# A change to a kernel

A Trainium2 kernel in raw Bass. Each change is traced through the code before it is run; then its result is given, and at the end why.

## The inputs

From the reference program:

~~~python
kernel_name = 'mk_xattn_ffn_d1_seqx_r8_068f8f'
~~~

The reference program's inputs, by name, type and shape:

~~~text
x: float32 [8, 128, 512]
ctx_4096: float32 [8, 128, 512]
L0_xattn_Wq: float32 [512, 4096]
L0_xattn_Wk: float32 [512, 512]
L0_xattn_Wv: float32 [512, 512]
L0_xattn_Wo: float32 [4096, 512]
L0_ffn_w_gate: float32 [1376, 512]
L0_ffn_w_up: float32 [1376, 512]
L0_ffn_w_down: float32 [512, 1376]
~~~

## The kernel

This version passes the check below. Parts that the changes do not touch are left out, as marked.

~~~python
from contextlib import ExitStack
import concourse.bass as bass
from concourse import mybir
F32 = mybir.dt.float32
F16 = mybir.dt.float16
I32 = mybir.dt.int32
ALU = mybir.AluOpType
ACT = mybir.ActivationFunctionType
AX = mybir.AxisListType
P = 128
B, T, H = 8, 128, 512
TOK = B * T
HC = H // P
NG, GH, D = 4, 8, 128
FF = 1376
FT = -(-FF // P)
BLK = 32
QUADS = 16
UNITS = 3 * FT
X_SCALE = 2.0 ** 6
W_SCALE = 2.0 ** 10
QKV_SCALE = 2.0 ** 6
P_SCALE = 2.0 ** 12
PROJ_OUT = QKV_SCALE / (X_SCALE * W_SCALE)
HEAD_OUT = QKV_SCALE / (P_SCALE * QKV_SCALE)
WO_OUT = 1.0 / (QKV_SCALE * W_SCALE)
SCORE = float(D) ** -0.5 / QKV_SCALE ** 2
QMAX = 65535.0
ROUND1 = 1.5 * 2.0 ** 23
SIG_STEPS = 65536.0
WMAX = 7.0
KB = 256
LATE = 12
P_ACT = range(5, 10)
OQ_AT = (0, 5, FT)
X2_AT = {12: (0, 1), 13: (2, 3), 14: (4, 5), 15: (6,)}
def last(g):
    return isinstance(g, int) and g == NG - 1
def build(nc, x, ctx_t, wq, wk, wv, wo, w_units, w_ready, out):
    stack = ExitStack()
    with stack:
        arena = stack.enter_context(nc.sbuf_tensor("arena", [P, 204 * KB], F32))
        def f32(kb, n):
            return arena[:, kb * KB:kb * KB + n]
        def f16(kb, n):
            return arena[:, kb * KB:kb * KB + n // 2].bitcast(F16)
        def small(name, shape, dt=F32):
            return stack.enter_context(nc.sbuf_tensor(name, shape, dt))
        def sem(name):
            return stack.enter_context(nc.semaphore(name))
# ... lines 51 to 53 left out
        wq_s = f16(96, 8192).rearrange("p (r c n) -> p r c n", r=2, c=HC)
        wo_s = f16(112, 16384).rearrange("p (b r h n) -> p b r h n", b=2, r=2, h=GH)
        q_s = f16(144, 8192).rearrange("p (b r h t) -> p b r h t", b=2, r=2, h=GH)
        p_s = f32(160, 1024).rearrange("p (h t) -> p h t", h=4)
        pt_s = f16(164, 2048).rearrange("p (r c t) -> p r c t", r=2, c=2)
        o_s = f16(168, 1024).rearrange("p (r t) -> p r t", r=2)
        wq_raw = f32(170, 1024).rearrange("p (s c n) -> p s c n", s=2, c=HC)
        wo_raw = f32(174, 1024).rearrange("p (s n) -> p s n", s=2)
# ... lines 62 to 66 left out
        xln = f32(144, 4096).rearrange("p (b h) -> p b h", b=B)
        wkv_raw = f32(96, 4096).rearrange("p (m c n) -> p m c n", m=2, c=HC)
        wkv_s = f16(128, 8192).rearrange("p (m r c n) -> p m r c n", m=2, r=2, c=HC)
        wgu = f16(0, 2 * FT * 1024).rearrange("p (u r n) -> p u r n", u=2 * FT, r=2)
        xln2 = f32(48, 4096).rearrange("p (b h) -> p b h", b=B)
        x2t = f32(80, 4096).rearrange("p (c t) -> p c t", c=HC)
        xq = f16(44, 8192).rearrange("p (r c t) -> p r c t", r=2, c=HC)
        up = f32(60, FT * TOK).rearrange("p (t n) -> p t n", t=FT)
        gate = f32(104, FT * TOK).rearrange("p (t n) -> p t n", t=FT)
        oq = f16(104, 2 * FT * TOK).rearrange("p (r t n) -> p r t n", r=2, t=FT)
# ... lines 77 to 79 left out
        ident = small("ident", [P, P])
        warm = small("warm", [P, 512], F16)
        nraw = small("nraw", [P, 4])
        nmax = small("nmax", [P, 4])
        psums = small("psums", [P, 4])
        rsum = small("rsum", [P, 4])
        mhalf = small("mhalf", [P, B])
        bn = small("bn", [P, B, 6])
        mv = small("mv", [P, B, 2])
# ... lines 89 to 98 left out
        worst_all = small("worst_all", [P, 2, 2])
        qc = small("qc", [P, 5, 12])
        QX, QG, QU, QP, QO = range(5)
        banks = [stack.enter_context(nc.psum_tensor(f"bank{i}", [P, 512], F32)) for i in range(8)]
        SC, TR, OB, YB, QB, WB = 0, 2, 4, 5, 6, 7
        ctx_loaded = [sem(f"ctx_loaded{c}") for c in range(HC + 1)]
        wk_loaded = [sem(f"wk_loaded{c}") for c in range(HC)]
        wv_loaded, x_loaded = sem("wv_loaded"), sem("x_loaded")
# ... lines 107 to 109 left out
        wg_loaded, wu_loaded, wd_loaded = sem("wg_loaded"), sem("wu_loaded"), sem("wd_loaded")
# ... lines 111 to 118 left out
        wq_hi, wq_lo, wo_hi, wo_lo = sem("wq_hi"), sem("wq_lo"), sem("wo_hi"), sem("wo_lo")
        pool_passed, sp_passed, nraw_out = sem("pool_passed"), sem("sp_passed"), sem("nraw_out")
        sc_mm, max_out, exp_out, rsum_out, norm_out = (sem(n) for n in ("sc_mm", "max_out", "exp_out", "rsum_out", "norm_out"))
        tr_mm, pt_hi, tr_free = sem("tr_mm"), sem("pt_hi"), sem("tr_free")
        pv_mm, o_hi, o_lo = sem("pv_mm"), sem("o_hi"), sem("o_lo")
        wo_mm, y_add = sem("wo_mm"), sem("y_add")
        q_mm, q_hi, q_lo = sem("q_mm"), sem("q_hi"), sem("q_lo")
# ... lines 126 to 147 left out
        ready_d = w_ready.rearrange("u p n -> p u n")
        block = stack.enter_context(nc.Block())
        @block.sync
        def _(sp):
# ... lines 152 to 157 left out
            def load_wq(g, j):
                n = g * GH + j
                if not (isinstance(g, int) and g == 0 and j < 2):
                    sp.wait_ge(wq_lo, n - 1)
                    sp.sem_inc(sp_passed, 1)
                sp.dma_start(wq_raw[:, j % 2], wq_d[:, :, bass.ds(n * D, D)]).then_inc(wq_loaded[j % 2], 16)
# ... lines 164 to 173 left out
            def load_unit(g, k):
                sp.wait_ge(w_norm, g * FT + k + 1)
                sp.sem_inc(sp_passed, 1)
                sp.dma_start(f_raw, units_d[:, bass.ds(g * FT + k, 1), :].rearrange("p a n -> p (a n)")).then_inc(f_loaded, 16)
            def store_unit(g, k):
                sp.wait_ge(w_lo, g * FT + k + 2)
                sp.sem_inc(sp_passed, 1)
                sp.dma_start(ready_d[:, bass.ds(g * FT + k, 1), :].rearrange("p a n -> p (a n)"),
                             f_out[:, k % 2].rearrange("p r n -> p (r n)")).then_inc(w_stored[k % 2], 16)
            for s in w_stored:
                sp.sem_inc(s, 16)
            with sp.Fori(0, NG - 1) as g:
                load_unit(g, 0)
                for k in range(QUADS):
                    if k < GH:
                        load_wo(g + 1, k)
                    if k == 7:
                        load_wq(g + 1, 0)
                        load_wq(g + 1, 1)
                    if 9 <= k <= 11:
                        load_wq(g + 1, 2 * (k - 8))
                        load_wq(g + 1, 2 * (k - 8) + 1)
                    if 1 <= k <= FT:
                        store_unit(g, k - 1)
                    if k < FT - 1:
                        load_unit(g, k + 1)
            for j, s in enumerate(w_stored):
                sp.wait_ge(s, 16 + 16 * (NG - 1) * ((FT + 1 - j) // 2))
            sp.wait_ge(pv_mm, 2 * QUADS + 1)
            wgu_flat = wgu.rearrange("p u r n -> p u (r n)")
            sp.dma_start(wgu_flat[:, 0:FT], ready_d[:, 0:FT]).then_inc(wg_loaded, 16)
            sp.dma_start(wgu_flat[:, FT:2 * FT], ready_d[:, FT:2 * FT]).then_inc(wu_loaded, 16)
            sp.wait_ge(wo_mm, NG * QUADS + 1)
            sp.dma_start(wd_s.rearrange("p u r n -> p u (r n)"), ready_d[:, 2 * FT:UNITS]).then_inc(wd_loaded, 16)
            for b in range(B):
                sp.wait_ge(y_ready, b + 5)
                sp.dma_start(out_d[:, b, :], y[:, b, :]).then_inc(stored, 16)
            sp.wait_ge(stored, 16 * B)
        @block.tensor
        def _(pe):
# ... lines 214 to 269 left out
            def q_head(bank, h, pair, k):
                return three(banks[bank][:, (h % 2) * 256:(h % 2) * 256 + 256],
                             lambda r, c: wq_s[:, r, c, h * D:(h + 1) * D],
                             lambda r, c: src_t[:, 5, r, c, pair * 256:(pair + 1) * 256], HC)
            def scores(g, k, extra=0):
                t = g * QUADS + k
                if k % 4 < 2:
                    pe.wait_ge(q_lo, t + 2 + k % 4)
                b, hq, buf = k // 2, k % 2, (k // 4) % 2
                for j in range(2):
                    if not (isinstance(g, int) and g == 0 and k == 0):
                        pe.wait_ge(exp_out, 4 * t - 2 + 2 * j)
                    for hh in (2 * j, 2 * j + 1):
                        h = hq * 4 + hh
                        o = banks[SC + j][:, (hh % 2) * 256:(hh % 2) * 256 + 256].rearrange("p (u t) -> p u t", u=2)
                        for n, (i, r) in enumerate(((0, 0), (0, 1), (1, 0))):
                            mm = nc.tensor.matmul(o, q_s[:, buf, i, h, (b % 2) * P:(b % 2) * P + P],
                                                  kv5[:, g + 1, r, :, b * P:(b + 1) * P], start=n == 0, stop=n == 2)
                    mm.then_inc(sc_mm, 1)
            def transpose_p(g, k):
                t = g * QUADS + k
                pe.wait_ge(norm_out, t + 1)
                for c in range(2):
                    pe.wait_ge(tr_free, 2 * t + c + 1)
                    for hh in range(4):
                        mm = nc.tensor.transpose(banks[TR + c][:, hh * P:(hh + 1) * P], p_s[:, hh, c * P:(c + 1) * P], ident[:, :])
                    mm.then_inc(tr_mm, 1)
            def head_out(g, k):
                t, b = g * QUADS + k, k // 2
                for c in range(2):
                    pe.wait_ge(tr_free, 2 * t + c + 3)
                    for n, (i, r) in enumerate(((0, 0), (0, 1), (1, 0))):
                        mm = nc.tensor.matmul(banks[OB][:, :], kv[:, g + 1, 2 + i, (c * B + b) * P:(c * B + b + 1) * P],
                                              pt_s[:, r, c, :], start=c == 0 and n == 0, stop=c == 1 and n == 2)
                mm.then_inc(pv_mm, 1)
            def project(g, k):
                t, b, hq = g * QUADS + k, k // 2, k % 2
                if k == 0:
                    pe.wait_ge(wo_lo, g * GH + GH)
                if hq == 0:
                    pe.wait_ge(y_add, g * B + b + 1)
                par = g % 2
                pe.wait_ge(o_hi, t + 1)
                for hh in range(4):
                    for r in range(2):
                        nc.tensor.matmul(banks[YB][:, :], o_s[:, 0, hh * P:(hh + 1) * P], wo_s[:, par, r, hq * 4 + hh, :],
                                         start=hq == 0 and hh == 0 and r == 0, stop=False)
                pe.wait_ge(o_lo, t + 1)
                for hh in range(4):
                    mm = nc.tensor.matmul(banks[YB][:, :], o_s[:, 1, hh * P:(hh + 1) * P], wo_s[:, par, 0, hq * 4 + hh, :],
                                          start=False, stop=hq == 1 and hh == 3)
                mm.then_inc(wo_mm, 1)
# ... lines 322 to 328 left out
            def transpose_x2(b):
                pe.wait_ge(ln2_out, b + 1)
                if b >= 2:
                    pe.wait_ge(x2_copied, b - 1)
                for c in range(HC):
                    mm = nc.tensor.transpose(banks[QB + b % 2][:, c * P:(c + 1) * P], xln2[:, b, c * P:(c + 1) * P], ident[:, :])
                mm.then_inc(x2_mm, 1)
            def step(g, k):
                t = g * QUADS + k
                scores(*((g, k + 1) if k < QUADS - 1 else (g + 1, 0)))
                transpose_p(g, k)
                if not last(g) and 1 <= k <= FT:
                    transpose_w(g, k - 1)
                pair = (k // 4 + 1) % 4
                if k >= 12:
                    pe.wait_ge(wq_lo, g * GH + GH + 2 * (k % 4) + 2)
                pe.wait_ge(q_lo, t + 4)
                q_head(QB, 2 * (k % 4), pair, k)
                head_out(g, k)
                q_head(QB, 2 * (k % 4) + 1, pair, k).then_inc(q_mm, 1)
                project(g, k)
            def late_step(k):
                if k < QUADS - 1:
                    scores(NG - 1, k + 1)
                transpose_p(NG - 1, k)
                for b in X2_AT[k]:
                    transpose_x2(b)
                if k > LATE:
                    project(NG - 1, k - 1)
                head_out(NG - 1, k)
            for f in range(4):
                if f == 3:
                    pe.wait_ge(kv_free, 36)
                    scores(0, 0)
                pe.wait_ge(wq_lo, 2 * f + 2)
                if f == 0:
                    pe.wait_ge(xt_free, 12)
                if f >= 2:
                    pe.wait_ge(q_lo, f - 1)
                q_head(QB + f % 2, 2 * f, 0, 0)
                q_head(QB + f % 2, 2 * f + 1, 0, 0).then_inc(q_mm, 1)
            with pe.Fori(0, NG - 1) as g:
                for k in range(QUADS):
                    step(g, k)
# ... lines 373 to 380 left out
            def ffn_part(m, th, t, c):
                for n, (i, j) in enumerate(((0, 0), (0, 1), (1, 0))):
                    mm = nc.tensor.matmul(banks[t % 4][:, :], wgu[:, m * FT + t, i, c * P:(c + 1) * P],
                                          xq[:, j, c, bass.ds(th * 512, 512)],
                                          start=c == 0 and n == 0, stop=c == HC - 1 and n == 2)
                return mm
            def ffn_tiles(m, th, first, mm_sem, free_sem):
                for t in range(first, FT):
                    pe.wait_ge(free_sem, th * FT + t + 1)
                    for c in range(HC):
                        mm = ffn_part(m, th, t, c)
                    mm.then_inc(mm_sem, 1)
            pe.wait_ge(wg_loaded, 16)
            for c in range(HC):
                pe.wait_ge(xq_lo, c + 1)
                for t in range(3):
# ... lines 397 to 404 left out
            for c in range(HC):
                pe.wait_ge(xq_lo, HC + c + 1)
                mm = ffn_part(0, 1, 0, c)
            mm.then_inc(g_mm, 1)
            ffn_tiles(0, 1, 1, g_mm, g_free)
            pe.wait_ge(wu_loaded, 16)
            for t in range(4):
                pe.wait_ge(g_free, 2 * FT + min(t, 2) + 1)
                for c in range(HC):
# ... lines 414 to 433 left out
        def _(act):
            def hi(dst, src, scale):
                return nc.scalar.activation(dst, src, ACT.Copy, scale=scale)
# ... lines 437 to 445 left out
            def wo_part(g, j):
                act.wait_ge(wo_loaded[j % 2], g * (16 * GH // 2) + 16 * (j // 2 + 1))
                hi(wo_s[:, g % 2, 0, j, :], wo_raw[:, j % 2], W_SCALE).then_inc(wo_hi, 1)
# ... lines 449 to 471 left out
            with act.Fori(0, 2) as i:
                for j in range(4):
                    v_hi(i * 4 + 24 + j + 1, i * 512 + (B + j) * P, j)
                    act.wait_ge(wo_loaded[j % 2], i * 32 + 16 * (j // 2 + 1))
                    hi(wo_s[:, 0, 0, bass.ds(i * 4 + j, 1), :].rearrange("p a n -> p (a n)"), wo_raw[:, j % 2], W_SCALE).then_inc(wo_hi, 1)
            def q_part(f, buf, head, bank):
                act.wait_ge(q_mm, f + 1)
                hi(q_s[:, buf, 0, head:head + 2, :], banks[bank][:, :].rearrange("p (h t) -> p h t", h=2), PROJ_OUT).then_inc(q_hi, 1)
            def exps(t):
                act.wait_ge(tr_mm, 2 * t)
                for hh in range(4):
                    act.wait_ge(max_out, 2 * t + hh // 2 + 1)
                    nc.scalar.activation(p_s[:, hh, :], banks[SC + hh // 2][:, (hh % 2) * 256:(hh % 2) * 256 + 256], ACT.Exp,
                                             bias=nmax[:, hh:hh + 1], scale=SCORE, accum_out=psums[:, hh:hh + 1]).then_inc(exp_out, 1)
            def unit_hi(g, k):
                v = g * FT + k
                act.wait_ge(w_mm, v + 2)
                act.wait_ge(w_stored[k % 2], (g * ((FT + 1 - k % 2) // 2) + k // 2 + 1) * 16)
                hi(f_out[:, k % 2, 0], banks[WB][:, :], W_SCALE).then_inc(w_hi, 1)
            def step(g, k):
                t = g * QUADS + k
                final, late = last(g), last(g) and k >= LATE
                for c in range(2):
                    act.wait_ge(tr_mm, 2 * t + c + 1)
                    hi(pt_s[:, 0, c, :], banks[TR + c][:, :], 1.0).then_inc(pt_hi, 1)
                if not (final and k == QUADS - 1):
                    exps(t + 1)
                if late:
                    for b in X2_AT[k]:
                        copy_x2(b)
                if not final and 1 <= k <= FT:
                    unit_hi(g, k - 1)
                act.wait_ge(pv_mm, t + 1)
                act.wait_ge(wo_mm, t + 1)
                hi(o_s[:, 0, :], banks[OB][:, :], HEAD_OUT).then_inc(o_hi, 1)
                if not late:
                    q_part(t + 4, (k // 4 + 1) % 2, 2 * (k % 4), QB)
                if not final and 1 <= k <= GH:
                    wo_part(g + 1, k - 1)
            def copy_x2(b):
                act.wait_ge(x2_mm, b + 1)
                nc.scalar.activation(x2t[:, :, b * P:(b + 1) * P], banks[QB + b % 2][:, :].rearrange("p (c t) -> p c t", c=HC),
                                     ACT.Copy, scale=1.0).then_inc(x2_copied, 1)
            for f in range(4):
                if f == 3:
                    exps(0)
                q_part(f, 0, 2 * f, QB + f % 2)
            with act.Fori(0, NG - 1) as g:
                for k in range(QUADS):
                    step(g, k)
# ... lines 522 to 584 left out
        def _(dve):
            def lo(dst, src, part, scale):
                return nc.vector.scalar_tensor_tensor(out=dst, in0=src, scalar=scale, in1=part, op0=ALU.mult, op1=ALU.subtract)
# ... lines 588 to 591 left out
                dve.wait_ge(dve_chain, chained[0])
            dve.sem_inc(kv_free, 4)
            dve.sem_inc(xt_free, 4)
            dve.sem_inc(tr_free, 2)
            dve.sem_inc(y_add, 1)
            dve.sem_inc(w_lo, 1)
            dve.sem_inc(g_free, 3)
# ... lines 599 to 652 left out
            def q_part(f, buf, head, bank):
                dve.wait_ge(q_hi, f + 1)
                lo(q_s[:, buf, 1, head:head + 2, :], banks[bank][:, :].rearrange("p (h t) -> p h t", h=2),
                   q_s[:, buf, 0, head:head + 2, :], PROJ_OUT).then_inc(q_lo, 1)
            def maxima(t):
                for j in range(2):
                    dve.wait_ge(sc_mm, 2 * t + j + 1)
                    nc.vector.tensor_reduce(nraw[:, 2 * j:2 * j + 2], banks[SC + j][:, :].rearrange("p (h t) -> p h t", h=2),
                                            AX.X, ALU.max, negate=True).then_inc(nraw_out, 1)
                for j in range(2):
                    dve.wait_ge(nraw_out, 2 * t + j + 1)
                    nc.vector.tensor_scalar(nmax[:, 2 * j:2 * j + 2], nraw[:, 2 * j:2 * j + 2], SCORE, None, ALU.mult).then_inc(max_out, 1)
            def reciprocals(t):
                dve.wait_ge(exp_out, 4 * t + 4)
                nc.vector.reciprocal(rsum[:, :], psums[:, :]).then_inc(rsum_out, 1)
            def unit_scales(g, k):
                v, s = g * FT + k, k % 2
                dve.wait_ge(f_loaded, (v + 1) * 16)
                dve.wait_ge(w_dq, v + 1 if k == 0 else v)
                nc.vector.tensor_reduce(amax[:, s, :], f_raw.rearrange("p (n k) -> p n k", k=BLK), AX.X, ALU.max,
                                        apply_absolute_value=True).then_inc(amax_out, 1)
                dve.wait_ge(amax_out, v + 1)
                nc.vector.tensor_scalar(wscale[:, s, :], amax[:, s, :], 1.0 / WMAX, 1e-12, ALU.mult, ALU.max).then_inc(wscale_fl, 1)
                dve.wait_ge(wscale_fl, v + 1)
                nc.vector.reciprocal(winv[:, s, :], wscale[:, s, :]).then_inc(wscale_out, 1)
# ... lines 678 to 683 left out
            def unit_lo(g, k):
                dve.wait_ge(w_hi, g * FT + k + 1)
                lo(f_out[:, k % 2, 1], banks[WB][:, :], f_out[:, k % 2, 0], W_SCALE).then_inc(w_lo, 1)
# ... lines 687 to 689 left out
            def ln2_stats(b):
                dve.wait_ge(y_add, (NG - 1) * B + b + 2)
                nc.vector.bn_stats(bn[:, b, :], y[:, b, :]).then_inc(ln2_stat, 1)
                dve.wait_ge(ln2_stat, b + 1)
                nc.vector.bn_aggr(mv[:, b, :], bn[:, b, :]).then_inc(ln2_mv, 1)
                dve.wait_ge(ln2_mv, b + 1)
                nc.vector.tensor_scalar(veps[:, b:b + 1], mv[:, b, 1:2], 1e-5, None, ALU.add).then_inc(ln2_var, 1)
                if b == B - 1:
                    y_extremes(b)
            def ln2_apply(b):
                dve.wait_ge(ln2_rstd, b + 1)
                nc.vector.tensor_scalar(xln2[:, b, :], y[:, b, :], mv[:, b, 0:1], rstd[:, b:b + 1], ALU.subtract, ALU.mult).then_inc(ln2_out, 1)
                if b < B - 1:
                    y_extremes(b)
                dve.wait_ge(y_ext_out, b + 1)
                nc.vector.tensor_scalar(stats[:, QX, :, b], y_ext[:, b, :], mv[:, b, 0:1], rstd[:, b:b + 1],
                                        ALU.subtract, ALU.mult).then_inc(x2_stat, 1)
            def add_y(b, t):
                dve.wait_ge(wo_mm, t + 2)
                nc.vector.scalar_tensor_tensor(out=y[:, b, :], in0=banks[YB][:, :], scalar=WO_OUT, in1=y[:, b, :],
                                               op0=ALU.mult, op1=ALU.add).then_inc(y_add, 1)
            def step(g, k):
                t = g * QUADS + k
                final, late = last(g), last(g) and k >= LATE
                if not (final and k == QUADS - 1):
                    maxima(t + 1)
                for c in range(2):
                    dve.wait_ge(pt_hi, 2 * t + c + 1)
                    lo(pt_s[:, 1, c, :], banks[TR + c][:, :], pt_s[:, 0, c, :], 1.0).then_inc(tr_free, 1)
                if not final and k < FT:
                    unit_scales(g, k)
                if not (final and k == QUADS - 1):
                    reciprocals(t + 1)
                if not final and 1 <= k <= FT:
                    unit_lo(g, k - 1)
                if late and k > LATE and k % 2 == 0:
                    add_y(k // 2 - 1, t - 1)
                if final and k >= 2 and k % 2 == 0:
                    ln2_stats(k // 2 - 1)
                dve.wait_ge(o_hi, t + 1)
                lo(o_s[:, 1, :], banks[OB][:, :], o_s[:, 0, :], HEAD_OUT).then_inc(o_lo, 1)
                if not final and k < FT:
                    unit_round(g, k)
                if not late:
                    q_part(t + 4, (k // 4 + 1) % 2, 2 * (k % 4), QB)
                if not final:
                    if 1 <= k <= GH:
                        j = k - 1
                        dve.wait_ge(wo_hi, g * GH + GH + j + 1)
                        par = (g + 1) % 2
                        lo(wo_s[:, par, 1, j, :], wo_raw[:, j % 2], wo_s[:, par, 0, j, :], W_SCALE).then_inc(wo_lo, 1)
                    if 9 <= k <= 12:
                        for j in (2 * (k - 9), 2 * (k - 9) + 1):
                            dve.wait_ge(wq_hi, g * GH + GH + j + 1)
                            lo(wq_s[:, 1, :, j * D:(j + 1) * D], wq_raw[:, j % 2], wq_s[:, 0, :, j * D:(j + 1) * D],
                               W_SCALE).then_inc(wq_lo, 1)
                if final and k >= 2 and k % 2 == 0:
                    ln2_apply(k // 2 - 1)
                if k % 2 and not late:
                    add_y(k // 2, t)
            for f in range(4):
                if f == 3:
                    maxima(0)
                    reciprocals(0)
                q_part(f, 0, 2 * f, QB + f % 2)
            with dve.Fori(0, NG - 1) as g:
                for k in range(QUADS):
                    step(g, k)
            for k in range(QUADS):
                step(NG - 1, k)
            add_y(B - 1, NG * QUADS - 1)
            ln2_stats(B - 1)
            ln2_apply(B - 1)
            def quantisers(number, tensors):
# ... lines 764 to 898 left out
        def _(pool):
# ... lines 900 to 902 left out
            nc.gpsimd.affine_select(out=ident[:, :], in_=ident[:, :], compare_op=ALU.not_equal, fill=1.0, base=0,
                                    pattern=[[-1, P]], channel_multiplier=1).then_inc(ident_set, 1)
            pool.wait_ge(mhalf_set, 1)
            pool.wait_ge(ln_var, 1)
            nc.gpsimd.tensor_tensor(rstd[:, :], veps[:, :], mhalf[:, :], ALU.pow).then_inc(ln_rstd, 1)
            def normalise(t):
                pool.wait_ge(rsum_out, t + 1)
                pool.sem_inc(pool_passed, 1)
                for hh in range(4):
                    last = nc.gpsimd.tensor_scalar(p_s[:, hh, :], p_s[:, hh, :], rsum[:, hh:hh + 1], P_SCALE, ALU.mult, ALU.mult)
                last.then_inc(norm_out, 1)
            def blocks(ap):
                return ap.rearrange("p (n k) -> p n k", k=BLK)
            def spread(scales):
                return scales.unsqueeze(2).to_broadcast([P, H // BLK, BLK])
            def unit_normalise(g, k):
                v, s = g * FT + k, k % 2
                pool.wait_ge(wscale_out, v + 1)
                pool.wait_ge(w_mm, v + 1 if k == 0 else v)
                nc.gpsimd.tensor_tensor(blocks(f_w[:, s, :]), blocks(f_raw), spread(winv[:, s, :]), ALU.mult).then_inc(w_norm, 1)
            def unit_dequantise(g, k):
                v, w = g * FT + k, blocks(f_w[:, k % 2, :])
                pool.wait_ge(w_round, v + 1)
                nc.gpsimd.tensor_tensor(w, w, spread(wscale[:, k % 2, :]), ALU.mult).then_inc(w_dq, 1)
            def ln2_root(b):
                pool.wait_ge(ln2_var, b + 1)
                nc.gpsimd.tensor_tensor(rstd[:, b:b + 1], veps[:, b:b + 1], mhalf[:, b:b + 1], ALU.pow).then_inc(ln2_rstd, 1)
            def step(g, k):
                t, final = g * QUADS + k, last(g)
                if not final and 9 <= k <= 12:
                    pool.wait_ge(q_mm, t + 4)
                    for j in (2 * (k - 9), 2 * (k - 9) + 1):
                        pool.wait_ge(wq_loaded[j % 2], g * (16 * GH // 2) + 16 * GH // 2 + 16 * (j // 2 + 1))
                        pool.sem_inc(pool_passed, 1)
                        nc.gpsimd.tensor_scalar(wq_s[:, 0, :, j * D:(j + 1) * D], wq_raw[:, j % 2], W_SCALE, 1.0,
                                                ALU.mult, ALU.mult).then_inc(wq_hi, 1)
                if not final and k < FT:
                    unit_normalise(g, k)
                if not (final and k == QUADS - 1):
                    normalise(t + 1)
                if not final and k < FT:
                    unit_dequantise(g, k)
                if final and k >= 2 and k % 2 == 0:
                    ln2_root(k // 2 - 1)
            pool.sem_inc(w_norm, 1)
            pool.sem_inc(w_dq, 1)
            normalise(0)
            with pool.Fori(0, NG - 1) as g:
                for k in range(QUADS):
                    step(g, k)
# ... lines 953 to 971 left out
def kernel(**inputs):
# ... lines 973 to 994 left out
    for name, a in laid_out.items():
        arrays[f"in_{name}"] = _np.ascontiguousarray(a)
        args.append(nc.dram_tensor(f"in_{name}", a.shape, _mybir.dt.from_np(a.dtype), kind="ExternalInput").ap())
    args.append(nc.dram_tensor("w_ready", (UNITS, P, 2 * H), F16, kind="Internal").ap())
    args.append(nc.dram_tensor("out_0", (B, T, H), F32, kind="ExternalOutput").ap())
# ... lines 1000 to 1003 left out
~~~

## The check

Each version is built for the chip and then run in the instruction-level simulator with its race detector on. The run must end, and the outputs must be finite and agree with the reference within bounds. A version can fail by a data race, a semaphore race, a deadlock, NaN or inf, wrong values, a read of memory that it has not written, or a refusal by the build. The simulator fills memory that was never written with NaN and refuses most reads of bytes that still belong to an earlier tile. The race detector takes semaphore waits and drains, with what follows from them, as order. Queue order serves between TensorE's matmuls and transposes, except in the row-tile case below; on another engine it does not order a compute instruction's write after an earlier compute instruction's read, whatever the distance. It also counts as data races, when nothing orders them, two engines on one PSUM bank and 32-partition quadrant, reads included; two matmuls from different row tiles of one tiling mode into one bank and quadrant; and two Pool instructions in which different Q7 cores both read or both write the same 16 partitions, the cores being counted from each operand's start partition. A wait on an engine's compute instruction covers its earlier compute instructions. Most reads of SBUF or PSUM bytes last written under another tensor's name are refused, padding included.

## Change 1, to the kernel above

~~~diff
--- before.py
+++ after.py
@@ -30,7 +30,9 @@
 SIG_STEPS = 65536.0
 WMAX = 7.0
 KB = 256
-LATE = 12
+AHEAD = 2
+Q_AHEAD = 6
+LATE = QUADS - Q_AHEAD
 P_ACT = range(5, 10)
 OQ_AT = (0, 5, FT)
 X2_AT = {12: (0, 1), 13: (2, 3), 14: (4, 5), 15: (6,)}
@@ -54,8 +56,9 @@
         wq_s = f16(96, 8192).rearrange("p (r c n) -> p r c n", r=2, c=HC)
         wo_s = f16(112, 16384).rearrange("p (b r h n) -> p b r h n", b=2, r=2, h=GH)
         q_s = f16(144, 8192).rearrange("p (b r h t) -> p b r h t", b=2, r=2, h=GH)
-        p_s = f32(160, 1024).rearrange("p (h t) -> p h t", h=4)
-        pt_s = f16(164, 2048).rearrange("p (r c t) -> p r c t", r=2, c=2)
+        p_s = f32(160, 2048).rearrange("p (b c h t) -> p b c h t", b=2, c=2, h=4)
+        p_16 = f16(0, 4096).rearrange("p (b r n) -> p b r n", b=2, r=2)
+        pt_s = f16(8, 4096).rearrange("p (b r c t) -> p b r c t", b=2, r=2, c=2)
         o_s = f16(168, 1024).rearrange("p (r t) -> p r t", r=2)
         wq_raw = f32(170, 1024).rearrange("p (s c n) -> p s c n", s=2, c=HC)
         wo_raw = f32(174, 1024).rearrange("p (s n) -> p s n", s=2)
@@ -67,10 +70,10 @@
         xln = f32(144, 4096).rearrange("p (b h) -> p b h", b=B)
         wkv_raw = f32(96, 4096).rearrange("p (m c n) -> p m c n", m=2, c=HC)
         wkv_s = f16(128, 8192).rearrange("p (m r c n) -> p m r c n", m=2, r=2, c=HC)
-        wgu = f16(0, 2 * FT * 1024).rearrange("p (u r n) -> p u r n", u=2 * FT, r=2)
-        xln2 = f32(48, 4096).rearrange("p (b h) -> p b h", b=B)
+        wgu = f16(16, 2 * FT * 1024).rearrange("p (u r n) -> p u r n", u=2 * FT, r=2)
+        xln2 = f32(112, 4096).rearrange("p (b h) -> p b h", b=B)
         x2t = f32(80, 4096).rearrange("p (c t) -> p c t", c=HC)
-        xq = f16(44, 8192).rearrange("p (r c t) -> p r c t", r=2, c=HC)
+        xq = f16(0, 8192).rearrange("p (r c t) -> p r c t", r=2, c=HC)
         up = f32(60, FT * TOK).rearrange("p (t n) -> p t n", t=FT)
         gate = f32(104, FT * TOK).rearrange("p (t n) -> p t n", t=FT)
         oq = f16(104, 2 * FT * TOK).rearrange("p (r t n) -> p r t n", r=2, t=FT)
@@ -81,8 +84,8 @@
         warm = small("warm", [P, 512], F16)
         nraw = small("nraw", [P, 4])
         nmax = small("nmax", [P, 4])
-        psums = small("psums", [P, 4])
-        rsum = small("rsum", [P, 4])
+        psums = small("psums", [P, 2, 4])
+        rsum = small("rsum", [P, 2, 4])
         mhalf = small("mhalf", [P, B])
         bn = small("bn", [P, B, 6])
         mv = small("mv", [P, B, 2])
@@ -99,8 +102,9 @@
         worst_all = small("worst_all", [P, 2, 2])
         qc = small("qc", [P, 5, 12])
         QX, QG, QU, QP, QO = range(5)
-        banks = [stack.enter_context(nc.psum_tensor(f"bank{i}", [P, 512], F32)) for i in range(8)]
-        SC, TR, OB, YB, QB, WB = 0, 2, 4, 5, 6, 7
+        psum = stack.enter_context(nc.psum_tensor("bank", [P, 8, 512], F32))
+        banks = [psum[:, i, :] for i in range(8)]
+        SC, OB, YB, QB, WB = 0, 4, 5, 6, 7
         ctx_loaded = [sem(f"ctx_loaded{c}") for c in range(HC + 1)]
         wk_loaded = [sem(f"wk_loaded{c}") for c in range(HC)]
         wv_loaded, x_loaded = sem("wv_loaded"), sem("x_loaded")
@@ -119,7 +123,7 @@
         wq_hi, wq_lo, wo_hi, wo_lo = sem("wq_hi"), sem("wq_lo"), sem("wo_hi"), sem("wo_lo")
         pool_passed, sp_passed, nraw_out = sem("pool_passed"), sem("sp_passed"), sem("nraw_out")
         sc_mm, max_out, exp_out, rsum_out, norm_out = (sem(n) for n in ("sc_mm", "max_out", "exp_out", "rsum_out", "norm_out"))
-        tr_mm, pt_hi, tr_free = sem("tr_mm"), sem("pt_hi"), sem("tr_free")
+        p_hi, p_lo, pt_loaded = sem("p_hi"), sem("p_lo"), [sem("pt_loaded0"), sem("pt_loaded1")]
         pv_mm, o_hi, o_lo = sem("pv_mm"), sem("o_hi"), sem("o_lo")
         wo_mm, y_add = sem("wo_mm"), sem("y_add")
         q_mm, q_hi, q_lo = sem("q_mm"), sem("q_hi"), sem("q_lo")
@@ -182,27 +186,38 @@
                              f_out[:, k % 2].rearrange("p r n -> p (r n)")).then_inc(w_stored[k % 2], 16)
             for s in w_stored:
                 sp.sem_inc(s, 16)
+            def turn_p(t, k):
+                sp.wait_ge(p_lo, t + 1)
+                sp.sem_inc(sp_passed, 1)
+                sp.dma_start_transpose(pt_s[:, k % 2].rearrange("p r c (h t) -> p (r c h) t", h=4),
+                                       p_16[:, k % 2].rearrange("p r n -> p (r n)")).then_inc(pt_loaded[k % 2], 16)
+            turn_p(0, 0)
             with sp.Fori(0, NG - 1) as g:
                 load_unit(g, 0)
                 for k in range(QUADS):
                     if k < GH:
                         load_wo(g + 1, k)
-                    if k == 7:
+                    if k == 5:
                         load_wq(g + 1, 0)
                         load_wq(g + 1, 1)
-                    if 9 <= k <= 11:
-                        load_wq(g + 1, 2 * (k - 8))
-                        load_wq(g + 1, 2 * (k - 8) + 1)
+                    if 7 <= k <= 9:
+                        load_wq(g + 1, 2 * (k - 6))
+                        load_wq(g + 1, 2 * (k - 6) + 1)
+                    turn_p(g * QUADS + k + 1, k + 1)
                     if 1 <= k <= FT:
                         store_unit(g, k - 1)
                     if k < FT - 1:
                         load_unit(g, k + 1)
             for j, s in enumerate(w_stored):
                 sp.wait_ge(s, 16 + 16 * (NG - 1) * ((FT + 1 - j) // 2))
-            sp.wait_ge(pv_mm, 2 * QUADS + 1)
             wgu_flat = wgu.rearrange("p u r n -> p u (r n)")
-            sp.dma_start(wgu_flat[:, 0:FT], ready_d[:, 0:FT]).then_inc(wg_loaded, 16)
-            sp.dma_start(wgu_flat[:, FT:2 * FT], ready_d[:, FT:2 * FT]).then_inc(wu_loaded, 16)
+            for k in range(QUADS - 1):
+                turn_p((NG - 1) * QUADS + k + 1, k + 1)
+                if k == 1:
+                    sp.wait_ge(pv_mm, (NG - 1) * QUADS)
+                if 1 <= k <= FT:
+                    sp.dma_start(wgu_flat[:, k - 1], ready_d[:, k - 1]).then_inc(wg_loaded, 16)
+                    sp.dma_start(wgu_flat[:, FT + k - 1], ready_d[:, FT + k - 1]).then_inc(wu_loaded, 16)
             sp.wait_ge(wo_mm, NG * QUADS + 1)
             sp.dma_start(wd_s.rearrange("p u r n -> p u (r n)"), ready_d[:, 2 * FT:UNITS]).then_inc(wd_loaded, 16)
             for b in range(B):
@@ -277,30 +292,22 @@
                     pe.wait_ge(q_lo, t + 2 + k % 4)
                 b, hq, buf = k // 2, k % 2, (k // 4) % 2
                 for j in range(2):
-                    if not (isinstance(g, int) and g == 0 and k == 0):
-                        pe.wait_ge(exp_out, 4 * t - 2 + 2 * j)
+                    if not (isinstance(g, int) and g == 0 and k < 2):
+                        pe.wait_ge(exp_out, 4 * t - 6 + 2 * j)
                     for hh in (2 * j, 2 * j + 1):
                         h = hq * 4 + hh
-                        o = banks[SC + j][:, (hh % 2) * 256:(hh % 2) * 256 + 256].rearrange("p (u t) -> p u t", u=2)
+                        o = banks[SC + 2 * (k % 2) + j][:, (hh % 2) * 256:(hh % 2) * 256 + 256].rearrange("p (u t) -> p u t", u=2)
                         for n, (i, r) in enumerate(((0, 0), (0, 1), (1, 0))):
                             mm = nc.tensor.matmul(o, q_s[:, buf, i, h, (b % 2) * P:(b % 2) * P + P],
                                                   kv5[:, g + 1, r, :, b * P:(b + 1) * P], start=n == 0, stop=n == 2)
-                    mm.then_inc(sc_mm, 1)
-            def transpose_p(g, k):
-                t = g * QUADS + k
-                pe.wait_ge(norm_out, t + 1)
+                mm.then_inc(sc_mm, 1)
+            def head_out(g, k):
+                b = k // 2
+                pe.wait_ge(pt_loaded[k % 2], 16 * (g * (QUADS // 2) + k // 2 + 1))
                 for c in range(2):
-                    pe.wait_ge(tr_free, 2 * t + c + 1)
-                    for hh in range(4):
-                        mm = nc.tensor.transpose(banks[TR + c][:, hh * P:(hh + 1) * P], p_s[:, hh, c * P:(c + 1) * P], ident[:, :])
-                    mm.then_inc(tr_mm, 1)
-            def head_out(g, k):
-                t, b = g * QUADS + k, k // 2
-                for c in range(2):
-                    pe.wait_ge(tr_free, 2 * t + c + 3)
                     for n, (i, r) in enumerate(((0, 0), (0, 1), (1, 0))):
                         mm = nc.tensor.matmul(banks[OB][:, :], kv[:, g + 1, 2 + i, (c * B + b) * P:(c * B + b + 1) * P],
-                                              pt_s[:, r, c, :], start=c == 0 and n == 0, stop=c == 1 and n == 2)
+                                              pt_s[:, k % 2, r, c, :], start=c == 0 and n == 0, stop=c == 1 and n == 2)
                 mm.then_inc(pv_mm, 1)
             def project(g, k):
                 t, b, hq = g * QUADS + k, k // 2, k % 2
@@ -334,39 +341,44 @@
                     mm = nc.tensor.transpose(banks[QB + b % 2][:, c * P:(c + 1) * P], xln2[:, b, c * P:(c + 1) * P], ident[:, :])
                 mm.then_inc(x2_mm, 1)
             def step(g, k):
-                t = g * QUADS + k
-                scores(*((g, k + 1) if k < QUADS - 1 else (g + 1, 0)))
-                transpose_p(g, k)
+                t, q = g * QUADS + k, k + Q_AHEAD
+                scores(*((g, k + AHEAD) if k < QUADS - AHEAD else (g + 1, k + AHEAD - QUADS)))
                 if not last(g) and 1 <= k <= FT:
                     transpose_w(g, k - 1)
-                pair = (k // 4 + 1) % 4
-                if k >= 12:
-                    pe.wait_ge(wq_lo, g * GH + GH + 2 * (k % 4) + 2)
-                pe.wait_ge(q_lo, t + 4)
-                q_head(QB, 2 * (k % 4), pair, k)
-                head_out(g, k)
-                q_head(QB, 2 * (k % 4) + 1, pair, k).then_inc(q_mm, 1)
-                project(g, k)
+                if k >= 1:
+                    project(g, k - 1)
+                if LATE <= k < LATE + 4:
+                    pe.wait_ge(wq_lo, g * GH + GH + 2 * (k - LATE) + 2)
+                pe.wait_ge(q_lo, t + Q_AHEAD)
+                if k == QUADS - 1:
+                    head_out(g, k)
+                q_head(QB, 2 * (q % 4), (q // 4) % 4, k)
+                if k < QUADS - 1:
+                    head_out(g, k)
+                q_head(QB, 2 * (q % 4) + 1, (q // 4) % 4, k).then_inc(q_mm, 1)
+                if k == QUADS - 1:
+                    project(g, k)
             def late_step(k):
-                if k < QUADS - 1:
-                    scores(NG - 1, k + 1)
-                transpose_p(NG - 1, k)
-                for b in X2_AT[k]:
+                if k < QUADS - AHEAD:
+                    scores(NG - 1, k + AHEAD)
+                for b in X2_AT.get(k, ()):
                     transpose_x2(b)
-                if k > LATE:
-                    project(NG - 1, k - 1)
+                project(NG - 1, k - 1)
                 head_out(NG - 1, k)
-            for f in range(4):
+            for f in range(Q_AHEAD):
                 if f == 3:
                     pe.wait_ge(kv_free, 36)
                     scores(0, 0)
-                pe.wait_ge(wq_lo, 2 * f + 2)
+                if f == 5:
+                    scores(0, 1)
+                if f < 4:
+                    pe.wait_ge(wq_lo, 2 * f + 2)
                 if f == 0:
                     pe.wait_ge(xt_free, 12)
                 if f >= 2:
                     pe.wait_ge(q_lo, f - 1)
-                q_head(QB + f % 2, 2 * f, 0, 0)
-                q_head(QB + f % 2, 2 * f + 1, 0, 0).then_inc(q_mm, 1)
+                q_head(QB + f % 2, 2 * (f % 4), f // 4, 0)
+                q_head(QB + f % 2, 2 * (f % 4) + 1, f // 4, 0).then_inc(q_mm, 1)
             with pe.Fori(0, NG - 1) as g:
                 for k in range(QUADS):
                     step(g, k)
@@ -390,7 +402,7 @@
                     for c in range(HC):
                         mm = ffn_part(m, th, t, c)
                     mm.then_inc(mm_sem, 1)
-            pe.wait_ge(wg_loaded, 16)
+            pe.wait_ge(wg_loaded, 16 * FT)
             for c in range(HC):
                 pe.wait_ge(xq_lo, c + 1)
                 for t in range(3):
@@ -407,7 +419,7 @@
                 mm = ffn_part(0, 1, 0, c)
             mm.then_inc(g_mm, 1)
             ffn_tiles(0, 1, 1, g_mm, g_free)
-            pe.wait_ge(wu_loaded, 16)
+            pe.wait_ge(wu_loaded, 16 * FT)
             for t in range(4):
                 pe.wait_ge(g_free, 2 * FT + min(t, 2) + 1)
                 for c in range(HC):
@@ -477,12 +489,19 @@
             def q_part(f, buf, head, bank):
                 act.wait_ge(q_mm, f + 1)
                 hi(q_s[:, buf, 0, head:head + 2, :], banks[bank][:, :].rearrange("p (h t) -> p h t", h=2), PROJ_OUT).then_inc(q_hi, 1)
-            def exps(t):
-                act.wait_ge(tr_mm, 2 * t)
+            def exps(t, k, first=False):
+                if not first:
+                    act.wait_ge(p_lo, t - 1)
+                act.wait_ge(max_out, t + 1)
                 for hh in range(4):
-                    act.wait_ge(max_out, 2 * t + hh // 2 + 1)
-                    nc.scalar.activation(p_s[:, hh, :], banks[SC + hh // 2][:, (hh % 2) * 256:(hh % 2) * 256 + 256], ACT.Exp,
-                                             bias=nmax[:, hh:hh + 1], scale=SCORE, accum_out=psums[:, hh:hh + 1]).then_inc(exp_out, 1)
+                    bank = banks[SC + 2 * (k % 2) + hh // 2]
+                    nc.scalar.activation(p_s[:, k % 2, :, hh, :],
+                                         bank[:, (hh % 2) * 256:(hh % 2) * 256 + 256].rearrange("p (c t) -> p c t", c=2), ACT.Exp,
+                                         bias=nmax[:, hh:hh + 1], scale=SCORE,
+                                         accum_out=psums[:, k % 2, hh:hh + 1]).then_inc(exp_out, 1)
+            def p_upper(t, k):
+                act.wait_ge(norm_out, t + 1)
+                hi(p_16[:, k % 2, 0, :], p_s[:, k % 2].rearrange("p c h t -> p (c h t)"), 1.0).then_inc(p_hi, 1)
             def unit_hi(g, k):
                 v = g * FT + k
                 act.wait_ge(w_mm, v + 2)
@@ -490,32 +509,34 @@
                 hi(f_out[:, k % 2, 0], banks[WB][:, :], W_SCALE).then_inc(w_hi, 1)
             def step(g, k):
                 t = g * QUADS + k
-                final, late = last(g), last(g) and k >= LATE
-                for c in range(2):
-                    act.wait_ge(tr_mm, 2 * t + c + 1)
-                    hi(pt_s[:, 0, c, :], banks[TR + c][:, :], 1.0).then_inc(pt_hi, 1)
+                final, late, q = last(g), last(g) and k >= LATE, k + Q_AHEAD
                 if not (final and k == QUADS - 1):
-                    exps(t + 1)
-                if late:
-                    for b in X2_AT[k]:
-                        copy_x2(b)
+                    p_upper(t + 1, k + 1)
                 if not final and 1 <= k <= FT:
                     unit_hi(g, k - 1)
+                if not (final and k >= QUADS - AHEAD):
+                    exps(t + AHEAD, k + AHEAD)
+                if late:
+                    for b in X2_AT.get(k, ()):
+                        copy_x2(b)
+                if not final and 1 <= k <= GH:
+                    wo_part(g + 1, k - 1)
                 act.wait_ge(pv_mm, t + 1)
                 act.wait_ge(wo_mm, t + 1)
                 hi(o_s[:, 0, :], banks[OB][:, :], HEAD_OUT).then_inc(o_hi, 1)
                 if not late:
-                    q_part(t + 4, (k // 4 + 1) % 2, 2 * (k % 4), QB)
-                if not final and 1 <= k <= GH:
-                    wo_part(g + 1, k - 1)
+                    q_part(t + Q_AHEAD, (q // 4) % 2, 2 * (q % 4), QB)
             def copy_x2(b):
                 act.wait_ge(x2_mm, b + 1)
                 nc.scalar.activation(x2t[:, :, b * P:(b + 1) * P], banks[QB + b % 2][:, :].rearrange("p (c t) -> p c t", c=HC),
                                      ACT.Copy, scale=1.0).then_inc(x2_copied, 1)
-            for f in range(4):
+            for f in range(Q_AHEAD):
                 if f == 3:
-                    exps(0)
-                q_part(f, 0, 2 * f, QB + f % 2)
+                    exps(0, 0, first=True)
+                if f == 5:
+                    exps(1, 1, first=True)
+                    p_upper(0, 0)
+                q_part(f, f // 4, 2 * (f % 4), QB + f % 2)
             with act.Fori(0, NG - 1) as g:
                 for k in range(QUADS):
                     step(g, k)
@@ -592,7 +613,6 @@
                 dve.wait_ge(dve_chain, chained[0])
             dve.sem_inc(kv_free, 4)
             dve.sem_inc(xt_free, 4)
-            dve.sem_inc(tr_free, 2)
             dve.sem_inc(y_add, 1)
             dve.sem_inc(w_lo, 1)
             dve.sem_inc(g_free, 3)
@@ -654,17 +674,16 @@
                 dve.wait_ge(q_hi, f + 1)
                 lo(q_s[:, buf, 1, head:head + 2, :], banks[bank][:, :].rearrange("p (h t) -> p h t", h=2),
                    q_s[:, buf, 0, head:head + 2, :], PROJ_OUT).then_inc(q_lo, 1)
-            def maxima(t):
-                for j in range(2):
-                    dve.wait_ge(sc_mm, 2 * t + j + 1)
-                    nc.vector.tensor_reduce(nraw[:, 2 * j:2 * j + 2], banks[SC + j][:, :].rearrange("p (h t) -> p h t", h=2),
-                                            AX.X, ALU.max, negate=True).then_inc(nraw_out, 1)
-                for j in range(2):
-                    dve.wait_ge(nraw_out, 2 * t + j + 1)
-                    nc.vector.tensor_scalar(nmax[:, 2 * j:2 * j + 2], nraw[:, 2 * j:2 * j + 2], SCORE, None, ALU.mult).then_inc(max_out, 1)
-            def reciprocals(t):
+            def maxima(t, k):
+                dve.wait_ge(sc_mm, t + 1)
+                s = SC + 2 * (k % 2)
+                nc.vector.tensor_reduce(nraw[:, :], psum[:, s:s + 2, :].rearrange("p b (h t) -> p (b h) t", h=2),
+                                        AX.X, ALU.max, negate=True).then_inc(nraw_out, 1)
+                dve.wait_ge(nraw_out, t + 1)
+                nc.vector.tensor_scalar(nmax[:, :], nraw[:, :], SCORE, None, ALU.mult).then_inc(max_out, 1)
+            def reciprocals(t, k):
                 dve.wait_ge(exp_out, 4 * t + 4)
-                nc.vector.reciprocal(rsum[:, :], psums[:, :]).then_inc(rsum_out, 1)
+                nc.vector.reciprocal(rsum[:, k % 2, :], psums[:, k % 2, :]).then_inc(rsum_out, 1)
             def unit_scales(g, k):
                 v, s = g * FT + k, k % 2
                 dve.wait_ge(f_loaded, (v + 1) * 16)
@@ -710,20 +729,17 @@
                                                op0=ALU.mult, op1=ALU.add).then_inc(y_add, 1)
             def step(g, k):
                 t = g * QUADS + k
-                final, late = last(g), last(g) and k >= LATE
-                if not (final and k == QUADS - 1):
-                    maxima(t + 1)
-                for c in range(2):
-                    dve.wait_ge(pt_hi, 2 * t + c + 1)
-                    lo(pt_s[:, 1, c, :], banks[TR + c][:, :], pt_s[:, 0, c, :], 1.0).then_inc(tr_free, 1)
+                final, late, q = last(g), last(g) and k >= LATE, k + Q_AHEAD
+                if not final and 1 <= k <= FT:
+                    unit_lo(g, k - 1)
+                if not (final and k >= QUADS - AHEAD):
+                    maxima(t + AHEAD, k + AHEAD)
                 if not final and k < FT:
                     unit_scales(g, k)
-                if not (final and k == QUADS - 1):
-                    reciprocals(t + 1)
-                if not final and 1 <= k <= FT:
-                    unit_lo(g, k - 1)
-                if late and k > LATE and k % 2 == 0:
+                if k >= 2 and k % 2 == 0:
                     add_y(k // 2 - 1, t - 1)
+                if not (final and k >= QUADS - AHEAD):
+                    reciprocals(t + AHEAD, k + AHEAD)
                 if final and k >= 2 and k % 2 == 0:
                     ln2_stats(k // 2 - 1)
                 dve.wait_ge(o_hi, t + 1)
@@ -731,33 +747,35 @@
                 if not final and k < FT:
                     unit_round(g, k)
                 if not late:
-                    q_part(t + 4, (k // 4 + 1) % 2, 2 * (k % 4), QB)
+                    q_part(t + Q_AHEAD, (q // 4) % 2, 2 * (q % 4), QB)
                 if not final:
                     if 1 <= k <= GH:
                         j = k - 1
                         dve.wait_ge(wo_hi, g * GH + GH + j + 1)
                         par = (g + 1) % 2
                         lo(wo_s[:, par, 1, j, :], wo_raw[:, j % 2], wo_s[:, par, 0, j, :], W_SCALE).then_inc(wo_lo, 1)
-                    if 9 <= k <= 12:
-                        for j in (2 * (k - 9), 2 * (k - 9) + 1):
+                    if 7 <= k <= 10:
+                        for j in (2 * (k - 7), 2 * (k - 7) + 1):
                             dve.wait_ge(wq_hi, g * GH + GH + j + 1)
                             lo(wq_s[:, 1, :, j * D:(j + 1) * D], wq_raw[:, j % 2], wq_s[:, 0, :, j * D:(j + 1) * D],
                                W_SCALE).then_inc(wq_lo, 1)
                 if final and k >= 2 and k % 2 == 0:
                     ln2_apply(k // 2 - 1)
-                if k % 2 and not late:
+                if k == QUADS - 1:
                     add_y(k // 2, t)
-            for f in range(4):
+            for f in range(Q_AHEAD):
                 if f == 3:
-                    maxima(0)
-                    reciprocals(0)
-                q_part(f, 0, 2 * f, QB + f % 2)
+                    maxima(0, 0)
+                    reciprocals(0, 0)
+                if f == 5:
+                    maxima(1, 1)
+                    reciprocals(1, 1)
+                q_part(f, f // 4, 2 * (f % 4), QB + f % 2)
             with dve.Fori(0, NG - 1) as g:
                 for k in range(QUADS):
                     step(g, k)
             for k in range(QUADS):
                 step(NG - 1, k)
-            add_y(B - 1, NG * QUADS - 1)
             ln2_stats(B - 1)
             ln2_apply(B - 1)
             def quantisers(number, tensors):
@@ -905,12 +923,17 @@
             pool.wait_ge(mhalf_set, 1)
             pool.wait_ge(ln_var, 1)
             nc.gpsimd.tensor_tensor(rstd[:, :], veps[:, :], mhalf[:, :], ALU.pow).then_inc(ln_rstd, 1)
-            def normalise(t):
+            def normalise(t, k):
                 pool.wait_ge(rsum_out, t + 1)
                 pool.sem_inc(pool_passed, 1)
                 for hh in range(4):
-                    last = nc.gpsimd.tensor_scalar(p_s[:, hh, :], p_s[:, hh, :], rsum[:, hh:hh + 1], P_SCALE, ALU.mult, ALU.mult)
-                last.then_inc(norm_out, 1)
+                    done = nc.gpsimd.tensor_scalar(p_s[:, k % 2, :, hh, :], p_s[:, k % 2, :, hh, :], rsum[:, k % 2, hh:hh + 1], P_SCALE,
+                                                   ALU.mult, ALU.mult)
+                done.then_inc(norm_out, 1)
+            def p_lower(t, k):
+                pool.wait_ge(p_hi, t + 1)
+                nc.gpsimd.tensor_tensor(p_16[:, k % 2, 1, :], p_s[:, k % 2].rearrange("p c h t -> p (c h t)"), p_16[:, k % 2, 0, :],
+                                        ALU.subtract).then_inc(p_lo, 1)
             def blocks(ap):
                 return ap.rearrange("p (n k) -> p n k", k=BLK)
             def spread(scales):
@@ -929,24 +952,28 @@
                 nc.gpsimd.tensor_tensor(rstd[:, b:b + 1], veps[:, b:b + 1], mhalf[:, b:b + 1], ALU.pow).then_inc(ln2_rstd, 1)
             def step(g, k):
                 t, final = g * QUADS + k, last(g)
-                if not final and 9 <= k <= 12:
-                    pool.wait_ge(q_mm, t + 4)
-                    for j in (2 * (k - 9), 2 * (k - 9) + 1):
+                if not (final and k == QUADS - 1):
+                    p_lower(t + 1, k + 1)
+                if not final and 7 <= k <= 10:
+                    pool.wait_ge(q_mm, t + Q_AHEAD)
+                    for j in (2 * (k - 7), 2 * (k - 7) + 1):
                         pool.wait_ge(wq_loaded[j % 2], g * (16 * GH // 2) + 16 * GH // 2 + 16 * (j // 2 + 1))
                         pool.sem_inc(pool_passed, 1)
                         nc.gpsimd.tensor_scalar(wq_s[:, 0, :, j * D:(j + 1) * D], wq_raw[:, j % 2], W_SCALE, 1.0,
                                                 ALU.mult, ALU.mult).then_inc(wq_hi, 1)
                 if not final and k < FT:
                     unit_normalise(g, k)
-                if not (final and k == QUADS - 1):
-                    normalise(t + 1)
+                if not (final and k >= QUADS - AHEAD):
+                    normalise(t + AHEAD, k + AHEAD)
                 if not final and k < FT:
                     unit_dequantise(g, k)
                 if final and k >= 2 and k % 2 == 0:
                     ln2_root(k // 2 - 1)
             pool.sem_inc(w_norm, 1)
             pool.sem_inc(w_dq, 1)
-            normalise(0)
+            normalise(0, 0)
+            normalise(1, 1)
+            p_lower(0, 0)
             with pool.Fori(0, NG - 1) as g:
                 for k in range(QUADS):
                     step(g, k)
~~~

### Trace

1. Hunks in order:
- Constants: `AHEAD = 2`, `Q_AHEAD = 6`, `LATE = 10`.
- Arena: `p_s` doubles at 160–168 KiB; new `p_16` at 0–8; `pt_s` doubles and moves to 8–16; `wgu` moves to 16–60, `xln2` to 112–128, `xq` to 0–16.
- `psums` and `rsum` double. The eight PSUM tensors become one, and TR becomes a second score pair (banks 2, 3).
- Semaphores: `tr_mm`, `pt_hi` and `tr_free` go; `p_hi`, `p_lo` and two `pt_loaded` come.
- SP: `turn_p` transposes by DMA, `load_wq` comes two steps earlier, and `wgu` loads per unit.
- PE: scores two steps ahead, no `transpose_p`, project one step late, q six ahead.
- ACT, DVE and Pool: `exps`, `maxima`, `reciprocals`, `normalise` and `add_y` are reindexed; `p_upper` and `p_lower` are new.

2. Arena. `kv[:, g + 1, ...]` and `src_t[:, 5, ...]` imply 16 KiB slots from 0, so group g lives in slot g+1 and slot 0 is the context; the defining lines are left out. Can `p_16` overwrite live context? Its first write, `p_upper(0,0)`, follows norm, exp and `sc_mm`. PE issues scores(0,0) after all kv matmuls and after `kv_free` 36, so those reads are finished.

3. `wgu` 16–60 covers slots 1–3, used by groups 0–2. SP waits `pv_mm` ≥ 48 at final k=1, so head_out(47) and the older scores on PE are done. Group 3 reads slot 4 (64–80). Loads for k=1..11 cover 11 units per half, and PE waits 16*FT = 176 on each. Both `w_stored` waits come first. Ordered.

4. `xln2` 112–128 is `wo_s` parity 0, last read by group 2. Its first write is ln2_apply(0) at final k=2, after add_y waits on `wo_mm` beyond project(47). Group 3 uses parity 1 (128–144). Gate overlaps it later, but only after the x2 transposes earlier in PE order. `xq` over `p_16`/`pt_s` depends on the last y, hence on head_out(63). The bodies of `quantisers` and `xq_half` are left out.

5. Transpose layout. Source: [128, r·c·h·t = 2048] fp16; destination: [128, 16, 128]. Block (r c h) holds 128 keys, which become partitions; queries become the free dim. That matches `pt_s[:, k % 2, r, c, :]` with (h, query). `p_s` stores (c, h, t), and exp writes [P,2,128] for each head. The Trainium skill's DMA page asks for HWDGE, 2-byte dtype, an SBUF destination and a partition dim that is a multiple of 16: all are met, and only SP transposes, so two streams cannot corrupt each other. The 16-block form itself rests on the builder.

6. Could ACT overwrite `p_16` while a transpose still reads it? In step t, p_upper(t+1) rewrites the slot of t−1. ACT step t−1 waited `pv_mm` ≥ t, so head_out(t−1) passed its `pt_loaded` wait. p_lower(t+1) follows through `p_hi`. The same chain frees `pt_s` for turn_p(t+1). `pt_loaded` counts: t=0 gives 16, t=2 gives 32, t=48 gives 16*(24+1)=400. The next increment of a parity comes only after the previous PE wait, so no two increments compete.

7. `p_s`, `psums` and `rsum`: exps(t+2) waits `p_lo` ≥ t+1, meaning p_lower(t) is done, after p_upper(t) and normalise(t). reciprocals(t+2) waits for exps(t+2), so normalise(t)'s read of `rsum` is past. `nmax` and `nraw` are single: maxima(t+2) follows reciprocals(t+1), whose `exp_out` wait covers exps(t+1) and, through `max_out`, the old scaling. Closed.

8. Score banks: scores(t) waits 4t−6+2j, exactly exps(t−2) for heads 2j, 2j+1; t=2 gives 2 and 4. The maxima over `psum[:, s:s+2, :]` merges bank stride 512 with half stride 256. The advanced-details page of the Trainium skill states that one instruction may read several PSUM banks. ACT reads only after `max_out`; PE meanwhile writes the other pair.

9. q. At t=0, f=6 goes to buffer 1, heads 4–5. At t=2, f=8 enters buffer 0, last read by scores(3), issued in step 1; `q_hi` waits the later matmul. scores(t) with k%4=1 needs f=t+2, count t+3: the wait agrees. Prologue f=4, 5 fill pair 1; bank 7 is free for `transpose_w` since step 0 waits `q_lo` 6.

10. Wq. At k=7 Pool waits `q_mm` ≥ t+6=13 for g=0, f=12, the last use of heads 0–1 (step 6). PE uses new heads from step 10 under `wq_lo` 8+2=10. SP at k=7 waits for DVE step 7 before turn_p(8). Does that close a cycle? DVE step 7 needs head_out(7), turned at SP k=6; unit 7, loaded at k=6; Pool heads 0–1, loaded at k=5; and exps(9), needing p_lower(7). None needs turn_p(8). `load_wo` has left-out lines.

11. Project lag. Step k runs project(k−1), waiting `o_lo`, before head_out(k) overwrites OB; step 15 also runs project(15), protecting the next k=0. o_hi(t) waits `wo_mm` ≥ t+1, which project(t−1) supplies with the initial one. add_y at even k waits t+1, project(t−1), issued in that PE step; project(k even) waits `y_add` in step k+1. At k=15 add_y waits t+2, project(15), which needs only the earlier `o_lo`. No circle.

12. ACT's `wo_part` now precedes the `pv_mm` wait. At k=1, the previous step's `wo_mm` wait already covers the last project of group g−1, so its parity is free. unit_hi(k−1) before exps(t+2) needs `transpose_w`, which PE issues after scores(t+2); those wait exps(t) only.

13. Late steps: does transpose_x2(0) hit bank 6 before DVE's last q read? scores(3,13), now issued at k=11, waits `q_lo` ≥ 64, before the transposes at k=12. Batch 6 at k=15 needs ln2_apply(6) from DVE step 14, which needs project(13) in PE step 14. add_y(7) at k=15 waits `wo_mm` 65; the PE tail that issues project(15) is left out, but the base also deferred that call.

14. Numbers: p·4096 is split as fp16 hi plus an fp16 residual of at most about 2, with hi·hi, hi·lo and lo·hi products as before. Pool reads and writes SBUF only, all from partition 0. Precision is kept.

15. No fault stands. The riskiest new access is the `p_16`/`pt_s` reuse around the DMA transpose, closed by `pe.wait_ge(pt_loaded[k % 2], ...)` followed by `act.wait_ge(pv_mm, t + 1)`. What remains is the transpose builder's form and unseen address lines. The forecast is a pass.

Verdict before the run: it passes the check (chance of passing: 80 in 100).

### Result

The version passed the check. It also gave the right result on a Trainium2 chip.

## Why change 1 passed

A near version deadlocked:

~~~text
DeadlockException: Deadlock detected!
simulate(): machine quiescent with 7 timeline(s) still parked — deadlock:
  Core 0: DVE waits for ACT, ACT waits for PE, PE waits for DVE.
  The program has branches, so an instruction said to be still to come may never run.
  Core 0: DVE is stuck at I-7475 (TensorScalarPtr, kernel.py:608): o_hi (Sem159) is 14 and must be >= 15. ACT I-5610 (Activation, kernel.py:448) adds 1 on each pass of its loop, and ACT is stuck in that loop at I-6010; 31 more instructions would add to it.
[cut]
~~~

From that version to this one:

~~~diff
--- before.py
+++ after.py
@@ -348,5 +348,5 @@
                 if k >= 1:
                     project(g, k - 1)
-                if k >= LATE:
+                if LATE <= k < LATE + 4:
                     pe.wait_ge(wq_lo, g * GH + GH + 2 * (k - LATE) + 2)
                 pe.wait_ge(q_lo, t + Q_AHEAD)
~~~

The easiest place to break is the upper end of PE's wait for the next group's wq. PE may wait for `g * GH + GH + 2 * (k - LATE) + 2` only while DVE can still reach that count.

Four prologue waits, `2 * f + 2`, ask for `wq_lo` up to 8. In each group but the last DVE adds 8 more, two at each `k` under `if 7 <= k <= 10:`. In group 0 the count therefore ends at 16 and moves again only at k=7 of group 1.

With `LATE` = 10, PE waits for 10, 12, 14 and 16 at k=10 to 13. The passing line `if LATE <= k < LATE + 4:` stops there. Steps 14 and 15 reuse heads already covered.

The near version has `if k >= LATE:`, so k=14 asks for 8 + 8 + 2 = 18. PE halts before `head_out(g, k)`. ACT then most likely parks on `act.wait_ge(pv_mm, t + 1)` with 15, and DVE on `dve.wait_ge(o_hi, t + 1)` with 15. The message prints this last value: "o_hi (Sem159) is 14 and must be >= 15", and the ring DVE, ACT, PE. The part printed does not name PE's semaphore, so `wq_lo` comes from the code and the differing line.

The deciding rule is from the code: a wait must not ask for more increments than the waiting engine's own progress allows. The chip run was also correct.

The trace in hindsight. Steps 6 and 8 to 11 carry the pass. Step 10 reached the deciding wait but tested only its start, "wq_lo 8+2=10"; the end, 16 at k=13 and no wait at 14 or 15, was not counted.

Step 9, "Prologue f=4, 5 fill pair 1": they fill heads 0–3; f=6 and 7 supply heads 4–7.

Step 12, "those wait exps(t) only": for k%4 below 2 the scores also wait `q_lo`, at t+4 or t+5 seen from step t; earlier steps supply t+6, so its conclusion stands.

The result settles the 16-block transpose form and the unseen address lines. Steps 2, 4, 10, 11 and 13 rested partly on left-out lines.

To carry over. When a change moves a pipelined prefetch earlier, recount the last wait of the window as well as the first: the value asked for must not exceed what the producer can post before it depends on the waiter.
